# A change to a kernel

A Trainium2 kernel in raw Bass. Each change is traced through the code before it is run; then its result is given, and at the end why.

## The inputs

The reference program's inputs, by name, type and shape:

~~~text
x: float32 [1, 256, 1024]
ctx_4096: float32 [1, 4096, 1024]
L0_xattn_Wq: float32 [1024, 1024]
L0_xattn_bq: float32 [1024]
L0_xattn_Wk: float32 [1024, 1024]
L0_xattn_bk: float32 [1024]
L0_attn_Wq_down: float32 [1024, 128]
L0_attn_Wq_up: float32 [128, 1024]
L0_attn_Wq_rope: float32 [1024, 8192]
L0_attn_Wkv_down: float32 [1024, 128]
L0_attn_Wk_up: float32 [128, 1024]
L0_attn_Wv_up: float32 [128, 1024]
L0_attn_Wk_rope: float32 [1024, 64]
L0_attn_Wo: float32 [1024, 1024]
L0_ffn_W1: float32 [4096, 1024]
L0_ffn_b1: float32 [4096]
L0_ffn_W2: float32 [1024, 4096]
L0_ffn_b2: float32 [1024]
~~~

## The kernel

This version passes the check below. Parts that the changes do not touch are left out, as marked.

~~~python
import math
from contextlib import ExitStack
import concourse.bass as bass
from concourse import mybir
ALU = mybir.AluOpType
ACT = mybir.ActivationFunctionType
AX = mybir.AxisListType
F32 = mybir.dt.float32
F32R = mybir.dt.float32r
BF16 = mybir.dt.bfloat16
F16 = mybir.dt.float16
ds = bass.ds
P = 128
HALF = 512
# ... lines 15 to 30 left out
def f32(ap):
    return ap.bitcast(F32)
# ... lines 33 to 37 left out
def build(nc, x, ctx_in, Wq, bq, Wk, bk, Wqd, Wqu, Wqr, Wkvd, Wku, Wvu, Wkr, Wo, W1, b1, W2, b2, out):
    _, T, D = x.shape
    _, S, _ = ctx_in.shape
    F = W1.shape[0]
    QT, KT = T // P, D // P
    NCTX = S // HALF
# ... lines 44 to 60 left out
    with top:
# ... lines 62 to 65 left out
        bank = [top.enter_context(nc.psum_tensor(f"bank{i}", [P, HALF], F32)) for i in range(8)]
# ... lines 67 to 69 left out
        zero = sb(top, "zero", [P, HALF], F32R)
# ... lines 71 to 78 left out
        act_h = [act_all[:, i, :, :] for i in range(2)]
        act_l = [act_all[:, 2 + i, :, :] for i in range(2)]
# ... lines 81 to 88 left out
        COLS = [slice(h * HALF, (h + 1) * HALF) for h in range(2)]
# ... lines 90 to 109 left out
        def layernorm_part(dve, n, t, j):
            link = Chain(dve, ln_chain, (n * QT + t) * LN_LINKS + j)
            link(dve.bn_stats(stats[:, t, j, :], xr[:, t, j * HALF:(j + 1) * HALF]))
# ... lines 113 to 138 left out
        def y_row_dve(dve, n, t, h, ynat):
            dve.tensor_scalar(ynat[:, t, COLS[h]], xr[:, t, COLS[h]], mv[:, t, 0:1], lnv[:, 6, t:t + 1],
                              ALU.subtract, ALU.mult).then_inc(y_dve, 1)
# ... lines 142 to 163 left out
        with xs:
            WT_h = [sb(xs, f"xa_WT_h{i}", [P, KT, HALF], F32R) for i in range(2)]
            WT_l = [sb(xs, f"xa_WT_l{i}", [P, KT, HALF], F32R) for i in range(2)]
# ... lines 167 to 221 left out
            def query_gpsimd(pool):
# ... lines 223 to 227 left out
                for c in range(2):
                    for j in (2, 3):
                        pool.wait_ge(wk_hi, CH * c + j + 1)
                        pool.tensor_tensor(nat_l(c)[:, j, :], raw(c)[:, j, :], f32(nat_h(c)[:, j, :]),
                                           ALU.subtract).then_inc(wk_pool, 1)
            def main_q(pe, c, jj, between=None):
# ... lines 234 to 236 left out
                for k in range(KT):
                    pe.wait_ge(tb_lo, YT + KT * c + k + 1)
                    last = product(pe, bank[4 + v % 4][:, 0:T],
                                   (WT_h[c][:, k, jj * P:(jj + 1) * P], WT_l[c][:, k, jj * P:(jj + 1) * P]),
                                   (act_h[0][:, k, :], act_l[0][:, k, :]), k == 0, k == KT - 1)
# ... lines 242 to 244 left out
            def query_tensor(pe):
# ... lines 246 to 276 left out
                def wk_products(i, c):
# ... lines 278 to 280 left out
                    for j in range(CH):
# ... lines 282 to 286 left out
                        last = product(pe, bank[4 + v % 4][:, 0:T],
                                       (nat_h(c)[:, j, i * P:(i + 1) * P], nat_l(c)[:, j, i * P:(i + 1) * P]),
                                       (act_h[1][:, r, :], act_l[1][:, r, :]), r == 0, r == KT - 1)
# ... lines 290 to 295 left out
                for r in range(KT):
                    last = product(pe, bank[0][0:1, 0:T], (bk_h[:, r:r + 1], bk_l[:, r:r + 1]),
                                   (act_h[1][:, r, :], act_l[1][:, r, :]), r == 0, r == KT - 1)
# ... lines 299 to 318 left out
            def query_scalar(act):
# ... lines 320 to 328 left out
                def high(u, dst):
                    act.wait_ge(tb_ready, u + 1)
                    act.activation(dst, turned(u)[:, :], ACT.Copy).then_inc(tb_hi, 1)
                def high_q(r):
                    act.wait_ge(ob_ready, r + 1)
                    act.activation(act_h[1][:, r, :], bank[4 + r % 4][:, 0:T], ACT.Identity,
                                   bias=bqc[:, r:r + 1]).then_inc(ob_hi, 1)
                def high_wk(c):
                    landed(act, c, USE_WK)
                    act.wait_ge(ob_ready, CH * (c + 1))
                    for j in range(CH):
                        act.activation(nat_h(c)[:, j, :], raw(c)[:, j, :], ACT.Copy).then_inc(wk_hi, 1)
                for kk in range(YT):
                    high(kk, act_h[0][:, 2 * kk:2 * kk + 2, :].rearrange("p k q -> p (k q)"))
# ... lines 343 to 345 left out
                act.activation(bk_h[:, :], bkc[:, :], ACT.Copy).then_inc(bk_split, 1)
# ... lines 347 to 354 left out
                for i in range(KT):
                    v = KT + i
                    if i >= 4:
                        act.wait_ge(sb_ready, i - 3)
                        act.activation(WT_h[0][:, i - 4, :], bank[i - 4][:, :], ACT.Copy).then_inc(sb_hi, 1)
                    act.wait_ge(ob_ready, v + 1)
                    act.activation(act_h[0][:, i, :], bank[4 + v % 4][:, 0:T], ACT.Copy).then_inc(ob_hi, 1)
            def query_vector(dve):
# ... lines 363 to 377 left out
                def low(u, dst, hi):
                    dve.wait_ge(tb_hi, u + 1)
                    dve.tensor_tensor(dst, turned(u)[:, :], f32(hi), ALU.subtract).then_inc(tb_lo, 1)
                def low_q(r):
                    dve.wait_ge(ob_hi, r + 1)
                    dve.scalar_tensor_tensor(out=act_l[1][:, r, :], in0=bank[4 + r % 4][:, 0:T],
                                             scalar=bqc[:, r:r + 1], in1=f32(act_h[1][:, r, :]),
                                             op0=ALU.add, op1=ALU.subtract).then_inc(ob_lo, 1)
                def low_wk(c):
                    for j in (0, 1):
                        dve.wait_ge(wk_hi, CH * c + j + 1)
                        dve.tensor_tensor(nat_l(c)[:, j, :], raw(c)[:, j, :], f32(nat_h(c)[:, j, :]),
                                          ALU.subtract).then_inc(wk_dve, 1)
                for kk in range(YT):
                    low(kk, act_l[0][:, 2 * kk:2 * kk + 2, :].rearrange("p k q -> p (k q)"),
                        act_h[0][:, 2 * kk:2 * kk + 2, :].rearrange("p k q -> p (k q)"))
# ... lines 394 to 396 left out
                dve.tensor_tensor(bk_l[:, :], bkc[:, :], f32(bk_h[:, :]), ALU.subtract).then_inc(bk_split, 1)
# ... lines 398 to 412 left out
                for i in range(KT):
# ... lines 414 to 419 left out
                    if i >= 4:
                        dve.wait_ge(sb_hi, i - 3)
                        dve.tensor_tensor(WT_l[0][:, i - 4, :], bank[i - 4][:, :], f32(WT_h[0][:, i - 4, :]),
                                          ALU.subtract).then_inc(sb_lo, 1)
                    dve.wait_ge(ob_hi, v + 1)
                    dve.tensor_tensor(act_l[0][:, i, :], bank[4 + v % 4][:, 0:T], f32(act_h[0][:, i, :]),
                                      ALU.subtract).then_inc(ob_lo, 1)
            n_hi, n_dve, n_pool = sem("n_hi"), sem("n_dve"), sem("n_pool")
            def high_rows(act, b, n):
                landed(act, b, n)
                for j in range(CH):
                    act.activation(nat_h(b)[:, j, :], raw(b)[:, j, :], ACT.Copy).then_inc(n_hi, 1)
            def low_rows(eng, c1, b, js, done):
                for j in js:
                    eng.wait_ge(n_hi, c1 * CH + (j + 1))
                    eng.tensor_tensor(nat_l(b)[:, j, :], raw(b)[:, j, :], f32(nat_h(b)[:, j, :]), ALU.subtract).then_inc(done, 1)
# ... lines 436 to 458 left out
            def scores_tensor(pe, first_turn):
# ... lines 460 to 465 left out
                def step(c, b, n_next, ahead, first_turn=None):
                    if ahead:
                        landed(pe, 1 - b, n_next)
                    for k in range(KT):
# ... lines 470 to 476 left out
                        for kk in (2 * (k % 4), 2 * (k % 4) + 1):
                            if first_turn is not None and t == 1 and kk == FIRST_TURN_AT:
                                first_turn(0)
                            pe.wait_ge(sb_lo, c * KT + (kk + 1))
                            last = product(pe, sbank[:, :],
                                           (act_h[0][:, kk, t * P:(t + 1) * P], act_l[0][:, kk, t * P:(t + 1) * P]),
                                           (WT_h[b][:, kk, :], WT_l[b][:, kk, :]), kk == 0, kk == KT - 1)
# ... lines 484 to 494 left out
            def scores_scalar(act, first_exps, first_turned):
                act.sem_inc(s_out, SBANKS)
                def high(b, k, count):
                    act.wait_ge(sb_ready, count)
                    act.activation(WT_h[b][:, k, :], bank[k % 4][:, :], ACT.Copy).then_inc(sb_hi, 1)
                def scores_out(c, b, t):
                    act.wait_ge(s_ready, c * 2 + (2 + t + 1))
                    act.activation(scores[:, t, ds(c * HALF, HALF)], bank[4 + 2 * b + t][:, :],
# ... lines 503 to 526 left out
            def scores_vector(dve, first_low):
                def low(b, k, count):
                    dve.wait_ge(sb_hi, count)
                    dve.tensor_tensor(WT_l[b][:, k, :], bank[k % 4][:, :], f32(WT_h[b][:, k, :]),
                                      ALU.subtract).then_inc(sb_lo, 1)
# ... lines 532 to 535 left out
                def scores_maximum(c, t):
                    dve.wait_ge(s_out, c * 2 + (SBANKS + t + 1))
                    dve.tensor_reduce(cmax[:, t, ds(c, 1)], scores[:, t, ds(c * HALF, HALF)],
# ... lines 539 to 572 left out
            with at:
                prob = [sb(at, f"prob{i}", [P, QT, HALF]) for i in range(2)]
# ... lines 575 to 606 left out
                def attend_tensor(pe):
# ... lines 608 to 622 left out
                    def values(b, t, q, h, start, stop):
                        return product(pe, bank[4 + 2 * q + h][:, :],
                                       (pt_h[b][:, t, q * P:(q + 1) * P], pt_l[b][:, t, q * P:(q + 1) * P]),
                                       (nat_h(b)[:, t, h * HALF:(h + 1) * HALF],
                                        nat_l(b)[:, t, h * HALF:(h + 1) * HALF]), start, stop)
# ... lines 628 to 671 left out
                def attend_scalar(act):
                    def exp(c1, b, q):
                        act.activation(prob[b][:, q, :], scores[:, q, ds(c1 * HALF, HALF)], ACT.Exp,
# ... lines 675 to 682 left out
                    def first_turned(q):
                        act.wait_ge(pt_ready, 2 + q + 1)
                        act.activation(pt_h[0][:, :, q * P:(q + 1) * P], bank[q][:, :].rearrange("p (t k) -> p t k", t=CH),
                                       ACT.Copy).then_inc(pt_hi, 1)
                    def high_row(b, j):
                        act.activation(nat_h(b)[:, j, :], raw(b)[:, j, :], ACT.Copy).then_inc(n_hi, 1)
                    def turned(c1, b):
                        for h in range(2):
                            act.wait_ge(pt_ready, c1 * 2 + (2 + h + 1))
                            act.activation(pt_h[b][:, 2 * h:2 * h + 2, :].rearrange("p t q -> p (t q)"),
                                           bank[2 * b + h][:, :], ACT.Copy).then_inc(pt_hi, 1)
# ... lines 694 to 718 left out
                def attend_vector(dve):
                    dve.sem_inc(pt_lo, 2)
                    def low_p(c1, b):
                        for h in range(2):
                            dve.wait_ge(pt_hi, c1 * 2 + (h + 1))
                            dve.tensor_tensor(pt_l[b][:, 2 * h:2 * h + 2, :].rearrange("p t q -> p (t q)"),
                                              bank[2 * b + h][:, :],
                                              f32(pt_h[b][:, 2 * h:2 * h + 2, :].rearrange("p t q -> p (t q)")),
                                              ALU.subtract).then_inc(pt_lo, 1)
# ... lines 728 to 732 left out
                    def first_low(q):
                        dve.wait_ge(pt_hi, q + 1)
                        own = slice(q * P, (q + 1) * P)
                        dve.tensor_tensor(pt_l[0][:, :, own], bank[q][:, :].rearrange("p (t k) -> p t k", t=CH),
                                          f32(pt_h[0][:, :, own]), ALU.subtract).then_inc(pt_lo, 1)
# ... lines 738 to 758 left out
                    def add_attention(q, h):
                        dve.wait_ge(pv_done, NCTX + 1 + (1 + h if q else 0))
                        link(dve.scalar_tensor_tensor(
                            out=xr[:, q, h * HALF:(h + 1) * HALF], in0=bank[4 + 2 * q + h][:, :],
                            scalar=rden[:, q:q + 1], in1=xr[:, q, h * HALF:(h + 1) * HALF],
# ... lines 764 to 794 left out
        with ml:
# ... lines 796 to 798 left out
            vrest = onat
# ... lines 800 to 804 left out
            def value_part(kt, half, i):
                n = NHEADS // 2
                return V16[:, kt, half * n:(half + 1) * n, i * HEAD:(i + 1) * HEAD]
            def by_head(ap):
                return ap.rearrange("p (n d) -> p n d", d=HEAD)
            con_h = [act_h[1], ring[0][:, KT * GC:2 * KT * GC].bitcast(F32R).rearrange("p (k q) -> p k q", k=KT)]
            con_l = [act_l[1], ring[1][:, KT * GC:2 * KT * GC].bitcast(F32R).rearrange("p (k q) -> p k q", k=KT)]
# ... lines 812 to 814 left out
            yt_ready, yt_hi, yt_lo = sem("yt_ready"), sem("yt_hi"), sem("yt_lo")
            d_hi, d_lo = sem("d_hi"), sem("d_lo")
            e_ready, e_out, kr_hi, kr_lo, k_spread = sem("e_ready"), sem("e_out"), sem("kr_hi"), sem("kr_lo"), sem("k_spread")
            v_ready, v_hi, v_lo = sem("v_ready"), sem("v_hi"), sem("v_lo")
# ... lines 819 to 838 left out
            def split_w(pool, g):
# ... lines 840 to 843 left out
                for i in range(2):
                    pool.wait_ge(w_hi, g * 2 + i + 1)
                    pool.tensor_tensor(half_of(l, i), half_of(r, i), f32(half_of(h, i)), ALU.subtract).then_inc(w_lo, 1)
            SHIFT = 10.0 * math.log(2.0)
            filled, cleared, perm = sem("filled"), sem("cleared"), sem("perm")
            with ExitStack() as pr:
                downs = (down_kr, down_q[:, :, 0:P], down_q[:, :, P:2 * P])
                down_h = sb(pr, "down_h", [P, KT, 3 * P], F32R)
                down_l = sb(pr, "down_l", [P, KT, 3 * P], F32R)
                up_q, up_k, up_v = (sb(pr, n, [P, D]) for n in ("up_q", "up_k", "up_v"))
                by_dim = [sb(pr, f"by_dim_{n}", [P, KT, HEAD, HT]) for n in "qk"]
                cq, ckv = sb(pr, "cq", [P, T]), sb(pr, "ckv", [P, T])
                def spread_keys(sp, b):
                    sp.dma_start(f32(kmix[0:ROPE, b * GROUP:(b + 1) * GROUP, :]),
                                 f32(krope[0:ROPE, 1, :]).unsqueeze(1).to_broadcast([ROPE, GROUP, T])).then_inc(k_spread, 16)
                def content_sync(sp):
                    attended(sp)
                    for dst, w in ((up_q, Wqu), (up_k, Wku), (up_v, Wvu)):
                        sp.dma_start(dst[:, :], w).then_inc(in_up, 16)
                    sp.wait_ge(kr_hi, 2)
                    spread_keys(sp, 0)
                    for i in range(2):
                        sp.wait_ge(con_lo, i + 1)
                        store_tiles(sp, i, slice(0, 1), stored[0])
                def content_gpsimd(pool):
                    attended(pool)
                    y_rows_ready(pool, 1)
                    for b in range(QBUF):
                        pool.memset(f32(qmix[b][ROPE:ROPE + 32, :, :]), 0.0).then_inc(cleared, 1)
                    pool.memset(f32(kmix[ROPE:ROPE + 32, :, :]), 0.0).then_inc(cleared, 1)
                    for b in range(QBUF):
                        pool.tensor_copy(kmix[96:100, b * GROUP:(b + 1) * GROUP, :],
                                         ident[96:100, 96:100].unsqueeze(2).to_broadcast([GROUP, GROUP, T])).then_inc(cleared, 1)
                    pool.wait_ge(cleared, 2 * QBUF + 1)
                    for kt in range(QT):
                        pool.memset(V16[:, kt, :, 3 * HEAD:VW], 1.0).then_inc(filled, 1)
                    pool.wait_ge(filled, 2)
                    split_w(pool, 0)
                def content_tensor(pe):
                    def wait_for_rows():
                        pe.wait_ge(att_chain, 4)
                        keep_warm(pe, 4, 8)
                    transpose_rows(pe, onat, 1, yt_ready, between=wait_for_rows)
# ... lines 887 to 903 stand in the diff
                                pe.wait_ge(kr_lo, 2)
                            for t in range(2):
                                rows = by_dim[i][:, 2 * u + t, :, :].rearrange("p d h -> p (d h)")
                                last = pe.matmul(bank[4 + n % 4][:, t * T:(t + 1) * T], rows, c[:, :], start=True, stop=True)
                            last.then_inc(con_ready, 1)
                    for kt in range(QT):
                        for h in range(2):
                            pe.matmul(bank[2 * kt + h][:, :], ckv[:, kt * P:(kt + 1) * P],
                                      up_v[:, h * HALF:(h + 1) * HALF], start=True, stop=True).then_inc(v_ready, 1)
                def content_scalar(act):
                    def high_down(i):
                        act.activation(down_h[:, :, i * P:(i + 1) * P], downs[i], ACT.Copy).then_inc(d_hi, 1)
                    act.wait_ge(pv_done, NCTX + 3)
                    act.wait_ge(in_down, 64)
# ... lines 918 to 924 stand in the diff
                    for i in (1, 2):
                        high_down(i)
                    act.wait_ge(in_up, 48)
                    for dst, w in zip(by_dim, (up_q, up_k)):
                        act.activation(dst[:, :, :, :], w[:, :].rearrange("p (t h d) -> p t d h", h=HT, d=HEAD), ACT.Copy).then_inc(perm, 1)
                    act.wait_ge(e_ready, 1)
                    for s, rows in enumerate((slice(ROPE, P), slice(0, ROPE))):
                        act.activation(krope[rows, s, :], bank[6][rows, 0:T], ACT.Copy).then_inc(kr_hi, 1)
                    for i, dst in enumerate((cq, ckv)):
                        act.wait_ge(e_ready, i + 2)
                        act.activation(dst[:, :], bank[4 + i][:, 0:T], ACT.Copy).then_inc(e_out, 1)
                    for n in range(KT):
                        u, i = n // 2, n % 2
                        act.wait_ge(con_ready, n + 1)
                        act.activation(con_h[i][:, 2 * u:2 * u + 2, :].rearrange("p k q -> p (k q)"),
                                       bank[4 + n % 4][:, :], ACT.Copy).then_inc(con_hi, 1)
                    for kt in range(QT):
                        for h in range(2):
                            act.wait_ge(v_ready, 2 * kt + h + 1)
                            act.activation(value_part(kt, h, 0), by_head(bank[2 * kt + h][:, :]), ACT.Copy).then_inc(v_hi, 1)
                    load_exp(act, ident[:, 0:1])
                def content_vector(dve):
                    layernorm_factor(dve, 1, 1)
                    layernorm_shift(dve, 1, 1)
                    y_row_dve(dve, 1, 1, 0, onat)
                    def low_down(i):
                        dve.wait_ge(d_hi, i + 1)
# ... lines 952 to 959 stand in the diff
                                          ALU.subtract).then_inc(yt_lo, 1)
                    for i in (1, 2):
                        low_down(i)
                    for s, rows in enumerate((slice(0, ROPE), slice(ROPE, P))):
                        dve.wait_ge(kr_hi, 2)
                        dve.tensor_tensor(krope[rows, s, :], bank[6][rows, 0:T], f32(krope[rows, 1 - s, :]),
                                          ALU.subtract).then_inc(kr_lo, 1)
                    for n in range(KT):
                        u, i = n // 2, n % 2
                        dve.wait_ge(con_hi, n + 1)
                        dve.tensor_tensor(con_l[i][:, 2 * u:2 * u + 2, :].rearrange("p k q -> p (k q)"), bank[4 + n % 4][:, :],
                                          f32(con_h[i][:, 2 * u:2 * u + 2, :].rearrange("p k q -> p (k q)")),
                                          ALU.subtract).then_inc(con_lo, 1)
                    for kt in range(QT):
                        for h in range(2):
                            dve.wait_ge(v_hi, 2 * kt + h + 1)
                            dve.tensor_tensor(by_head(vrest[:, kt, h * HALF:(h + 1) * HALF]), by_head(bank[2 * kt + h][:, :]),
                                              value_part(kt, h, 0), ALU.subtract).then_inc(v_lo, 1)
            ot_hi, ot_lo = sem("ot_hi"), sem("ot_lo")
            rsum = sx2
            q_ready, q_hi, q_cp, q_lo = sem("q_ready"), sem("q_hi"), sem("q_cp"), sem("q_lo")
            mix_ready = [sem(f"mix_ready{b}") for b in range(QBUF)]
            mx_ready, nm_ready, nt_ready, m_row = sem("mx_ready"), sem("nm_ready"), sem("nt_ready"), sem("m_row")
            st_ready, ex_ready, p_hi, p_lo = sem("st_ready"), sem("ex_ready"), sem("p_hi"), sem("p_lo")
            val_mid, val_ready, pv_ready = sem("val_mid"), sem("val_ready"), sem("pv_ready")
            o_staged, o_norm = sem("o_staged"), sem("o_norm")
            o_stored = [sem("o_stored0"), sem("o_stored1")]
            o_loaded, o_sum, o_rec = [sem("o_loaded0"), sem("o_loaded1")], sem("o_sum"), sem("o_rec")
            w1_ready, w1_max, w1_first, w1_left = sem("w1_ready"), sem("w1_max"), sem("w1_first"), sem("w1_left")
            t_ready = sem("t_ready")
            RSQRT = float(HEAD + ROPE) ** -0.5
            def part(tile, i):
                return pv_parts[tile % 2][:, i, :]
            def stage_outputs(dve, g):
                dve.wait_ge(pv_ready, g + 1)
                if g >= 2:
                    dve.wait_ge(o_stored[g % 2], g // 2 * 16)
# ... lines 997 to 1035 left out
            def ot_high(act, i):
                act.wait_ge(o_norm, OT_PARTS[i][-1] + 1)
                act.activation(act_h[1][:, ot_part(i), :], oT[:, ot_part(i), :], ACT.Copy).then_inc(ot_hi, 1)
            def ot_low(dve, tiles):
                dve.wait_ge(ot_hi, ot_part_of(tiles[-1]) + 1)
                own = slice(tiles[0], tiles[-1] + 1)
                dve.tensor_tensor(act_l[1][:, own, :], oT[:, own, :], f32(act_h[1][:, own, :]),
                                  ALU.subtract).then_inc(ot_lo, len(tiles))
            def own_rows(q):
                return slice(q * P, (q + 1) * P)
            def ot_high_last(act, q):
                act.wait_ge(o_norm, LAST + 1 + q)
                act.activation(act_h[1][:, LAST, own_rows(q)], oT[:, LAST, own_rows(q)], ACT.Copy).then_inc(ot_hi, 1)
            def ot_low_last(dve, q):
                dve.wait_ge(ot_hi, len(OT_PARTS) + q)
                dve.tensor_tensor(act_l[1][:, LAST, own_rows(q)], oT[:, LAST, own_rows(q)], f32(act_h[1][:, LAST, own_rows(q)]),
                                  ALU.subtract).then_inc(ot_lo, 1)
            def wo_raw(k):
                return ring[k // 2 % 2][:, (k // 4 * 2 + k % 2) * D:(k // 4 * 2 + k % 2 + 1) * D]
            FIRST = -2
# ... lines 1056 to 1059 left out
            with ExitStack() as hd:
# ... lines 1061 to 1077 left out
                def heads_sync(sp):
# ... lines 1079 to 1103 left out
                    for g in range(FIRST, NG):
# ... lines 1105 to 1108 left out
                        if g == FIRST:
                            next_w(2)
                        if g < FIRST + 2:
                            spread_keys(sp, g - FIRST + 1)
                        if FIRST < g < FIRST + 3:
                            store_tiles(sp, g - FIRST - 1, slice(1, 2), stored_left)
# ... lines 1115 to 1139 left out
                def heads_tensor(pe):
                    def rope_q(g, pair, k0):
# ... lines 1142 to 1146 left out
                        if k0 == 0 and g == 0:
                            pe.wait_ge(v_lo, pair + 1)
# ... lines 1149 to 1151 left out
                        for k in (k0, k0 + 1):
                            last = product(pe, bank[pair][:, 0:T],
                                           (wh[b][:, k, pair * P:(pair + 1) * P], wl[b][:, k, pair * P:(pair + 1) * P]),
                                           (act_h[0][:, k, :], act_l[0][:, k, :]), k == 0, k == KT - 1)
                        if k == KT - 1:
                            last.then_inc(q_ready, 1)
                    def scores_q(g, h):
# ... lines 1159 to 1163 left out
                        if n == 0:
                            pe.wait_ge(v_lo, 2 * QT)
# ... lines 1166 to 1185 left out
                    def scores_k(g, h):
# ... lines 1187 to 1195 left out
                        for kt in range(QT):
                            o = bank[5 + h % 2][:, kt * T:(kt + 1) * T]
                            keys = slice(kt * P, (kt + 1) * P)
# ... lines 1199 to 1201 left out
                    def attend(g):
# ... lines 1203 to 1209 left out
                        steps = [(kt, p) for kt in range(QT) for p in (ph, pl)]
                        for kt, p in steps:
                            for h in range(GROUP):
                                last = pe.matmul(bank[7][h * VW:(h + 1) * VW, 0:T], V16[:, kt, g * GROUP + h, :],
                                                 p[g % 2][:, h, kt, :], start=(kt, p) == steps[0], stop=(kt, p) == steps[-1],
                                                 skip_group_check=True)
                        last.then_inc(pv_ready, 1)
                    def wo_product(k, q, h):
# ... lines 1218 to 1224 left out
                        last = product(pe, bank[2 * q + h][:, :],
                                       (act_h[1][:, k, q * P:(q + 1) * P], act_l[1][:, k, q * P:(q + 1) * P]),
                                       (WO_h[k][:, h * HALF:(h + 1) * HALF], WO_l[k][:, h * HALF:(h + 1) * HALF]),
# ... lines 1228 to 1238 left out
                    for g in range(FIRST, NG - 2):
# ... lines 1240 to 1288 left out
                            for h in range(2):
                                wo_product(k, q, h)
                def scale_w1(act, c, j):
                    act.activation(raw(c)[:, j, :], raw(c)[:, j, :], ACT.Copy,
                                   scale=rw1[:, CH * c + j:CH * c + j + 1]).then_inc(t_ready, 1)
                def heads_scalar(act):
                    def high_wo(k):
                        wo_landed(act, k)
                        act.wait_ge(st_ready, FREE_HIGH[k] * GROUP)
                        act.activation(WO_h[k], wo_raw(k), ACT.Copy).then_inc(wo_hi, 1)
                    def high_q(g, pair):
                        if not valid(g):
                            return
                        act.wait_ge(q_ready, g * 2 + pair + 1)
                        b, h = g % QBUF, 2 * pair
                        act.activation(qq[b][0:ROPE, :, h, :], bank[pair][0:ROPE, 0:T].unsqueeze(1).to_broadcast([ROPE, 2, T]),
                                       ACT.Copy).then_inc(q_hi, 1)
                        act.activation(qmix[b][0:ROPE, h + 1, :], bank[pair][ROPE:P, 0:T], ACT.Copy).then_inc(q_cp, 1)
                        act.activation(qrope[b][ROPE:P, h + 1, :], bank[pair][ROPE:P, 0:T], ACT.Copy).then_inc(q_hi, 1)
                    def max_rows(g):
                        if not valid(g):
                            return
                        act.wait_ge(nt_ready, g + 1)
                        act.activation(qmix[g % QBUF][96:100, :, :],
                                       bank[2][0:GROUP, 0:T].unsqueeze(1).to_broadcast([GROUP, GROUP, T]), ACT.Copy,
                                       bias=SHIFT / RSQRT).then_inc(m_row, 1)
                    def exps(g, h):
                        if not valid(g):
                            return
                        n = g * GROUP + h
                        act.wait_ge(st_ready, n + 1)
                        act.activation(bank[5 + h % 2][:, :], bank[5 + h % 2][:, :], ACT.Exp, scale=RSQRT).then_inc(ex_ready, 1)
                    def high_p(g, h):
                        if not valid(g):
                            return
                        n = g * GROUP + h
                        act.wait_ge(ex_ready, n + 1)
# ... lines 1326 to 1331 stand in the diff
                        exps(g, 1)
# ... lines 1333 to 1338 stand in the diff
                        high_p(g, 2)
                        if g == NG - 2:
                            max_rows(g + 1)
                        exps(g, 3)
                        high_p(g, 3)
                        if g == NG - 2:
                            high_wo(5)
                        else:
                            max_rows(g + 1)
                        if g in OT_AT:
                            ot_high(act, OT_AT[g])
                    for k in (6, 7):
                        high_wo(k)
                    store_outputs(act, NG - 1)
                    ot_high(act, 3)
                    load_outputs(act, NG - 1, range(2, GROUP))
                    act.wait_ge(q1_chain, 2)
                    act.wait_ge(w1_first, 16)
                    for j in range(2):
                        scale_w1(act, 0, j)
                    landed(act, 0, USE_W1)
                    scale_w1(act, 0, 2)
                    for q in range(QT):
                        ot_high_last(act, q)
                    scale_w1(act, 0, 3)
                def heads_vector(dve, link):
                    def maxima(g, h):
                        if valid(g):
                            dve.wait_ge(mx_ready, g * GROUP + h + 1)
                            dve.tensor_reduce(nmax[g % 2][:, :, h:h + 1], bank[3 + h % 2][:, :].rearrange("p (t k) -> p t k", t=QT),
                                              axis=AX.X, op=ALU.max, negate=True).then_inc(nm_ready, 1)
                    def low_q(g, pair):
                        if not valid(g):
                            return
                        dve.wait_ge(q_hi, g * GROUP + 2 * (pair + 1))
                        for s in range(2):
                            h = 2 * pair + s
                            own, other = slice(s * ROPE, (s + 1) * ROPE), slice((1 - s) * ROPE, (2 - s) * ROPE)
                            dve.tensor_tensor(qrope[g % QBUF][other, h, :], bank[pair][own, 0:T], f32(qrope[g % QBUF][own, h, :]),
                                              ALU.subtract).then_inc(q_lo, 1)
                    def low_p(g, h):
                        if valid(g):
                            dve.wait_ge(p_hi, g * GROUP + h + 1)
                            dve.tensor_tensor(pl[g % 2][:, h, :, :].rearrange("p k q -> p (k q)"), bank[5 + h % 2][:, :],
                                              ph[g % 2][:, h, :, :].rearrange("p k q -> p (k q)"), ALU.subtract).then_inc(p_lo, 1)
# ... lines 1384 to 1387 left out
                    for g in range(FIRST, NG):
# ... lines 1389 to 1393 left out
                            ot_low(dve, (OT_LOW_AT[g],))
                        low_p(g, 0)
                        maxima(g + 1, 2)
                        maxima(g + 1, 3)
                        low_p(g, 1)
                        if g == NG - 1:
                            ot_low(dve, (4, 5))
                        low_q(g + 2, 0)
                        low_q(g + 2, 1)
                        low_p(g, 2)
                        if valid(g - 1):
                            stage_outputs(dve, g - 1)
                        if g == NG - 1:
                            add_parts(dve, LAST - 1)
                        low_p(g, 3)
                        if g % 2 == 1 and LATE + (g + 1) // 2 < NF:
                            maximum_w1(LATE + (g + 1) // 2)
                    stage_outputs(dve, NG - 1)
                    invert_sums(dve, LAST - 1)
                    normalise(dve, LAST - 1)
                    dve.wait_ge(w1_max, NF - LATE)
                    link(dve.tensor_scalar(sw1[:, :], am1[:, :], 1.0 / QMAX, TINY_SCALE, ALU.mult, ALU.max))
                    link(dve.reciprocal(rw1[:, :], sw1[:, :]))
                    ot_low(dve, (LAST - 1,))
                    dve.wait_ge(wo_hi, KT - 4)
                    dve.tensor_tensor(WO_l[KT - 1], wo_raw(KT - 1), f32(WO_h[KT - 1]), ALU.subtract).then_inc(wo_dve, 1)
                    outputs_landed(dve, LAST)
                    dve.wait_ge(o_norm, LAST)
                    for q in range(QT):
                        own = own_rows(q)
                        dve.reciprocal(rsum[:, own], part(LAST, 3)[:, own]).then_inc(o_rec, 1)
                        dve.wait_ge(o_sum, LAST * 2 + 2 * (q + 1))
                        dve.wait_ge(o_rec, LAST + 1 + q)
                        dve.tensor_tensor(oT[:, LAST, own], oT[:, LAST, own], rsum[:, own], ALU.mult).then_inc(o_norm, 1)
                        ot_low_last(dve, q)
                def heads_gpsimd(pool):
                    def values():
# ... lines 1431 to 1438 stand in the diff
                        if weights(g + 3):
                            if g + 3 >= 2:
                                pool.wait_ge(q_ready, (g + 2) * 2)
                            else:
                                pool.wait_ge(e_ready, 3)
                            split_w(pool, g + 3)
                        if g == FIRST + 1:
                            values()
                        if g in ADD_AT:
                            add_parts(pool, ADD_AT[g])
                        if g in NORMALISE_AT:
                            normalise(pool, NORMALISE_AT[g])
                    for k in (4, 5, 6):
                        pool.wait_ge(wo_hi, k - 3)
                        pool.wait_ge(st_ready, FREE_LOW[k] * GROUP)
                        pool.tensor_tensor(WO_l[k], wo_raw(k), f32(WO_h[k]), ALU.subtract).then_inc(wo_pool, 1)
                    outputs_landed(pool, LAST)
                    for q in range(QT):
                        own = own_rows(q)
                        o = oT[:, LAST, own]
                        pool.tensor_tensor(o, part(LAST, 0)[:, own], part(LAST, 1)[:, own], ALU.add).then_inc(o_sum, 1)
                        pool.wait_ge(o_sum, LAST * 2 + 2 * q + 1)
                        pool.tensor_tensor(o, o, part(LAST, 2)[:, own], ALU.add).then_inc(o_sum, 1)
        ff = ExitStack()
        with ff:
            hT = sb(ff, "hT", [P, NF, T])
            yT, ym = hT[:, 0:KT, :], hT[:, KT:2 * KT, :]
            runmax, absh = sb(ff, "runmax", [P, T]), sb(ff, "absh", [P, 2, CH, T])
            rnd = [sb(ff, f"rnd{i}", [P, HALF]) for i in range(4)]
            W_all = sb(ff, "W_all", [P, 4, KT, HALF], F32R)
            W_h, W_l = ([W_all[:, 2 * b + i, :, :] for b in range(2)] for i in range(2))
            x2_done = sem("x2_done")
            y3_ready, q1_chain, q1_b, q1_hi, q1_lo = (
                sem(n) for n in ("y3_ready", "q1_chain", "q1_b", "q1_hi", "q1_lo"))
            y_inl, y_masked, m_ready = (sem(n) for n in ("y_inl", "y_masked", "m_ready"))
            m_max = sem("m_max")
            ys_act, ys_dve, ys_ready = (sem(n) for n in ("ys_act", "ys_dve", "ys_ready"))
# ... lines 1476 to 1508 left out
            def copy_factor(act, n, dst):
                act.wait_ge(row_spread, n + 1)
                act.activation(dst[:, :], bank[4][:, T:2 * T], ACT.Copy).then_inc(sx_copied, 1)
# ... lines 1512 to 1614 left out
            def ffn2_scalar(act):
                def scale_rows(c1, b, n, j):
                    if j == 0:
                        landed(act, b, n)
                    act.activation(raw(b)[:, j, :], raw(b)[:, j, :], ACT.Copy,
                                   scale=rw2[:, CH * b + j:CH * b + j + 1]).then_inc(t2_ready, 1)
                def high(c1, k):
                    act.wait_ge(j_rnd, c1 * KT + (4 + k + 1))
                    act.wait_ge(j_done, c1 * KT + (k + 1))
                    act.activation(V_h[:, k, :], rnd[k % 4][:, :], ACT.Copy).then_inc(j_hi, 1)
# ... lines 1625 to 1638 left out
                act.activation(unmag2[:, :], mag2[:, :], ACT.Copy, scale=-1.0).then_inc(unmag_ready, 1)
                act.wait_ge(b_ready, 4 + (NW1 + 1) * KT)
                act.activation(W_h[0][:, KT - 1, :], rnd[(KT - 1) % 4][:, :], ACT.Copy).then_inc(b_hi, 1)
# ... lines 1642 to 1681 left out
            def ffn2_gpsimd(pool):
                pool.sem_inc(j_lo, 4 + KT)
                def low(c1, k):
                    pool.wait_ge(j_hi, c1 * KT + (k + 1))
                    pool.tensor_tensor(V_l[:, k, :], rnd[k % 4][:, :], f32(V_h[:, k, :]), ALU.subtract).then_inc(j_lo, 1)
# ... lines 1687 to 1689 left out
            def ffn2_vector(dve):
# ... lines 1691 to 1697 left out
                def low_h(n):
                    dve.wait_ge(q2_hi, n + 1)
                    dve.scalar_tensor_tensor(out=tile(hq_l, n), in0=tile(hT, n), scalar=mag2[:, ds(n, 1)],
                                             in1=f32(tile(hq_h, n)), op0=ALU.subtract, op1=ALU.subtract).then_inc(q2_lo, 1)
                def rounded(c1, k, nq):
# ... lines 1703 to 1705 left out
                    dve.tensor_scalar(rnd[k % 4][:, :], bank[k % 4][:, :], m, m, ALU.add, ALU.subtract).then_inc(j_rnd, 1)
# ... lines 1707 to 1756 left out
            with nc.Block() as block:
                @block.sync
                def _(sp):
# ... lines 1760 to 1769 left out
                    sp.dma_start(raw(0)[:, :, 0:HALF], w1_t[2][:, :, 0:HALF]).then_inc(w1_left, 16)
                    sp.wait_ge(hb_ready, KT)
                    load(sp, 0, raw(0)[:, :, HALF:], w1_t[2][:, :, HALF:])
# ... lines 1773 to 1784 left out
                def _(pe):
# ... lines 1786 to 1842 left out
                    def first_step():
                        first_turn(4)
                        for k in range(KT):
                            pe.wait_ge(b_lo, 4 + k + 1)
                            pe.wait_ge(q1_lo, k + 1)
                            for j in range(CH):
                                last = product(pe, acc_first(j),
                                               (W_h[0][:, k, j * P:(j + 1) * P], W_l[0][:, k, j * P:(j + 1) * P]),
                                               (act_h[0][:, k, :], act_l[0][:, k, :]), False, k == KT - 1)
# ... lines 1852 to 1864 left out
                    def step(c, b):
                        for slot in range(4 * CH):
# ... lines 1867 to 1873 left out
                            for kk in (2 * part, 2 * part + 1):
                                if j == 0:
                                    pe.wait_ge(b_lo, c * KT + (4 + kk + 1))
                                last = product(pe, acc(j),
                                               (W_h[b][:, kk, j * P:(j + 1) * P], W_l[b][:, kk, j * P:(j + 1) * P]),
                                               (act_h[0][:, kk, :], act_l[0][:, kk, :]), kk == 0, kk == KT - 1)
# ... lines 1880 to 1893 left out
                def _(act):
                    def scale_rows(b, n, j, inverse):
                        if j == 0:
                            landed(act, b, n)
                        act.activation(raw(b)[:, j, :], raw(b)[:, j, :], ACT.Copy, scale=inverse).then_inc(t_ready, 1)
                    def high(c1, b, k):
                        act.wait_ge(b_ready, c1 * KT + (4 + k + 1))
                        act.activation(W_h[b][:, k, :], rnd[k % 4][:, :], ACT.Copy).then_inc(b_hi, 1)
# ... lines 1902 to 1934 left out
                    for kk in range(KT // 2):
                        act.wait_ge(y_inl, kk + 1)
                        for i in range(2):
                            k = 2 * kk + i
                            act.activation(ym[:, k, :], bank[4 + kk][:, i * T:(i + 1) * T], ACT.Copy,
# ... lines 1940 to 1945 left out
                    for h in range(2):
                        act.activation(onat[:, 0, COLS[h]], onat[:, 0, COLS[h]], ACT.Copy,
                                       scale=rowc[:, 2, 0:1]).then_inc(ys_act, 1)
                    for k in range(2):
                        act.wait_ge(q1_b, k + 1)
                        act.activation(act_h[0][:, k, :], yT[:, k, :], ACT.Copy).then_inc(q1_hi, 1)
                    def scale_left(j):
                        if j == 0:
                            act.wait_ge(w1_left, 16)
                        own = raw(0)[:, j, 0:HALF]
                        act.activation(own, own, ACT.Copy, scale=rw1[:, 2 * CH + j:2 * CH + j + 1])
                    def scale_right(j):
                        if j == 0:
                            landed(act, 0, USE_W1 + 1)
                        own = raw(0)[:, j, HALF:]
                        act.activation(own, own, ACT.Copy, scale=rw1[:, 2 * CH + j:2 * CH + j + 1]).then_inc(t_ready, 1)
                    def high_y(p):
                        act.wait_ge(q1_b, 2 * p + 2)
                        act.activation(act_h[0][:, 2 * p:2 * p + 2, :].rearrange("p k q -> p (k q)"), bank[2 + p][:, :],
                                       ACT.Copy).then_inc(q1_hi, 2)
# ... lines 1966 to 1990 left out
                def _(pool):
# ... lines 1992 to 1996 left out
                    def low(c1, b, k):
                        pool.wait_ge(b_hi, c1 * KT + (k + 1))
                        pool.tensor_tensor(W_l[b][:, k, :], rnd[k % 4][:, :], f32(W_h[b][:, k, :]),
                                           ALU.subtract).then_inc(b_lo, 1)
# ... lines 2001 to 2012 left out
                def _(dve):
# ... lines 2014 to 2020 left out
                    def rounded(c1, k, mag):
# ... lines 2022 to 2024 left out
                        dve.tensor_scalar(rnd[k % 4][:, :], bank[k % 4][:, :], m, m, ALU.add, ALU.subtract).then_inc(b_ready, 1)
                    def first_rounded(k):
# ... lines 2027 to 2029 left out
                        dve.tensor_scalar(rnd[k % 4][:, :], bank[FIRST_BANK[k]][:, :], m, m, ALU.add, ALU.subtract).then_inc(b_ready, 1)
# ... lines 2031 to 2067 left out
                    def add_heads(q, h):
                        dve.wait_ge(x2_ready, 2 * q + h + 1)
                        c = slice(h * HALF, (h + 1) * HALF)
# ... lines 2071 to 2091 left out
                    def columns_y(half):
                        for kk in (2 * half, 2 * half + 1):
                            dve.wait_ge(y3_ready, kk + 1)
                            link(dve.tensor_reduce(colmax1[:, 2 * kk:2 * kk + 2], bank[4 + kk][:, :].rearrange("p (k q) -> p k q", k=2),
# ... lines 2096 to 2119 left out
                    def codes_y(p):
                        dve.wait_ge(ys_ready, p + 1)
                        for i in range(2):
                            k = 2 * p + i
                            turned = bank[2 + p][:, i * T:(i + 1) * T]
                            dve.tensor_scalar(turned if p else yT[:, k, :], turned, mag1[:, k:k + 1],
                                              mag1[:, k:k + 1], ALU.add, ALU.subtract).then_inc(q1_b, 1)
                    def low_y(p):
                        dve.wait_ge(q1_hi, 2 * p + 2)
                        dve.tensor_tensor(act_l[0][:, 2 * p:2 * p + 2, :].rearrange("p k q -> p (k q)"), bank[2 + p][:, :],
                                          f32(act_h[0][:, 2 * p:2 * p + 2, :].rearrange("p k q -> p (k q)")),
                                          ALU.subtract).then_inc(q1_lo, 2)
                    first_rounded(2)
                    codes_y(0)
                    for k in range(2):
                        dve.wait_ge(q1_hi, k + 1)
                        dve.tensor_tensor(act_l[0][:, k, :], yT[:, k, :], f32(act_h[0][:, k, :]), ALU.subtract).then_inc(q1_lo, 1)
# ... lines 2137 to 2173 left out
~~~

## The check

Each version is built for the chip and then run in the instruction-level simulator with its race detector on. The run must end, and the outputs must be finite and agree with the reference within bounds. A version can fail by a data race, a semaphore race, a deadlock, NaN or inf, wrong values, a read of memory that it has not written, or a refusal by the build. The simulator fills memory that was never written with NaN and refuses most reads of bytes that still belong to an earlier tile. The race detector takes semaphore waits and drains, with what follows from them, as order. Queue order serves between TensorE's matmuls and transposes, except in the row-tile case below; on another engine it does not order a compute instruction's write after an earlier compute instruction's read, whatever the distance. It also counts as data races, when nothing orders them, two engines on one PSUM bank and 32-partition quadrant, reads included; two matmuls from different row tiles of one tiling mode into one bank and quadrant; and two Pool instructions in which different Q7 cores both read or both write the same 16 partitions, the cores being counted from each operand's start partition. A wait on an engine's compute instruction covers its earlier compute instructions. Most reads of SBUF or PSUM bytes last written under another tensor's name are refused, padding included.

## Change 1, to the kernel above

~~~diff
--- before.py
+++ after.py
@@ -887,17 +887,17 @@
                     for i in range(3):
                         for k in range(KT):
                             pe.wait_ge(d_lo, i + 1)
-                            pe.wait_ge(yt_lo, k // 2 + 1)
+                            pe.wait_ge(yt_lo, min(k + 1, k // 2 + 2))
                             last = product(pe, bank[(6, 4, 5)[i]][:, 0:T],
                                            (down_h[:, k, i * P:(i + 1) * P], down_l[:, k, i * P:(i + 1) * P]),
                                            (act_h[0][:, k, :], act_l[0][:, k, :]), k == 0, k == KT - 1)
                         last.then_inc(e_ready, 1)
                     pe.wait_ge(in_up, 48)
-                    pe.wait_ge(e_out, 2)
                     for u in range(KT // 2):
                         for i, c in enumerate((cq, ckv)):
                             n = 2 * u + i
                             pe.wait_ge(perm, i + 1)
+                            pe.wait_ge(e_out, i + 1)
                             if n >= 4:
                                 pe.wait_ge(con_lo, n - 3)
                             elif n == 2:
@@ -918,7 +918,10 @@
                     high_down(0)
                     layernorm_root(act, 1, 1)
                     y_row_act(act, 1, 1, 1, onat)
-                    for kk in range(KT // 2):
+                    act.wait_ge(yt_ready, 1)
+                    for k in range(2):
+                        act.activation(act_h[0][:, k, :], bank[0][:, k * T:(k + 1) * T], ACT.Copy).then_inc(yt_hi, 1)
+                    for kk in range(1, KT // 2):
                         act.wait_ge(yt_ready, kk + 1)
                         act.activation(act_h[0][:, 2 * kk:2 * kk + 2, :].rearrange("p k q -> p (k q)"),
                                        bank[kk][:, :], ACT.Copy).then_inc(yt_hi, 1)
@@ -952,8 +955,12 @@
                         dve.tensor_tensor(down_l[:, :, i * P:(i + 1) * P], downs[i],
                                           f32(down_h[:, :, i * P:(i + 1) * P]), ALU.subtract).then_inc(d_lo, 1)
                     low_down(0)
-                    for kk in range(KT // 2):
-                        dve.wait_ge(yt_hi, kk + 1)
+                    for k in range(2):
+                        dve.wait_ge(yt_hi, k + 1)
+                        dve.tensor_tensor(act_l[0][:, k, :], bank[0][:, k * T:(k + 1) * T], f32(act_h[0][:, k, :]),
+                                          ALU.subtract).then_inc(yt_lo, 1)
+                    for kk in range(1, KT // 2):
+                        dve.wait_ge(yt_hi, kk + 2)
                         dve.tensor_tensor(act_l[0][:, 2 * kk:2 * kk + 2, :].rearrange("p k q -> p (k q)"),
                                           bank[kk][:, :],
                                           f32(act_h[0][:, 2 * kk:2 * kk + 2, :].rearrange("p k q -> p (k q)")),
@@ -1326,6 +1333,12 @@
                         if g >= 2:
                             act.wait_ge(pv_ready, g - 1)
                         act.activation(ph[g % 2][:, h, :, :].rearrange("p k q -> p (k q)"), bank[5 + h % 2][:, :], ACT.Copy).then_inc(p_hi, 1)
+                    def value_mids():
+                        for kt in range(QT):
+                            for h in range(2):
+                                act.wait_ge(v_lo, 2 * kt + h + 1)
+                                act.activation(value_part(kt, h, 1), by_head(vrest[:, kt, h * HALF:(h + 1) * HALF]),
+                                               ACT.Copy).then_inc(val_mid, 1)
                     for g in range(FIRST, NG):
                         exps(g, 0)
                         high_p(g, 0)
@@ -1333,6 +1346,8 @@
                         high_q(g + 2, 0)
                         high_p(g, 1)
                         high_q(g + 2, 1)
+                        if g == FIRST:
+                            value_mids()
                         if g == NG - 2:
                             high_wo(4)
                         exps(g, 2)
@@ -1431,8 +1446,6 @@
                         for kt in range(QT):
                             for h in range(2):
                                 r = by_head(vrest[:, kt, h * HALF:(h + 1) * HALF])
-                                pool.wait_ge(v_lo, 2 * kt + h + 1)
-                                pool.tensor_copy(value_part(kt, h, 1), r).then_inc(val_mid, 1)
                                 pool.wait_ge(val_mid, 2 * kt + h + 1)
                                 pool.tensor_tensor(value_part(kt, h, 2), r, value_part(kt, h, 1), ALU.subtract).then_inc(val_ready, 1)
                     for g in range(FIRST, NG):
~~~

### Trace

1. The hunks, in order.
- PE, `content_tensor`: the `yt_lo` threshold before each product becomes `min(k + 1, k // 2 + 2)`. `pe.wait_ge(e_out, 2)` before the `u` loop becomes `pe.wait_ge(e_out, i + 1)` inside it. Touches act_h[0], act_l[0], banks 4 to 7, cq and ckv.
- ACT, `content_scalar`: the bank 0 copy into act_h[0][:, 0:2, :] is cut into two activations, one per k, each raising `yt_hi`. Banks 1 to 3 keep one each.
- DVE, `content_vector`: the bank 0 subtraction is cut the same way, with `yt_hi` thresholds k + 1, then kk + 2 for kk = 1 to 3.
- ACT, `heads_scalar`: a new `value_mids()` writes `value_part(kt, h, 1)` from vrest and raises `val_mid`, called at g == FIRST.
- Pool, `values()`: the `v_lo` wait and the `tensor_copy` go. The `val_mid` wait and the subtraction stay.

2. Sizes. A bank is [P, 512] F32. `act_h[0][:, 2 * kk:2 * kk + 2, :]` flattened matches `bank[kk][:, :]`, so 2T = 512 and T = 256. Two HALF columns make a row of xr, so D = 1024, KT = 8 and KT // 2 = 4. QT = T // P = 2. The new slices `bank[0][:, k * T:(k + 1) * T]` are columns 0:256 and 256:512, both inside bank 0, over all 128 partitions.

3. Do the new `yt_lo` thresholds match the new counts? DVE raises `yt_lo` twice for k = 0, 1 and once each for kk = 1, 2, 3, five in all. PE waits for 1, 2, 3, 3, 4, 4, 5, 5 at k = 0 to 7. At k = 2 count 3 is the kk = 1 subtraction, covering k = 2, 3. At k = 7 count 5 is kk = 3. Every index is covered, and no threshold exceeds 5.

4. Do the `yt_hi` thresholds match? ACT raises 1 and 2 for bank 0, then 3, 4, 5 for banks 1, 2, 3. DVE waits for 1 and 2, then kk + 2 = 3, 4, 5. As counts and as data for act_h[0], these agree.

5. Does splitting `e_out` let PE overwrite a bank too soon? The products use `bank[(6, 4, 5)[i]]`, so cq comes from bank 4 and ckv from bank 5. ACT copies cq and raises `e_out` to 1, then copies ckv and raises it to 2. At n = 0, PE waits for `e_out` 1, reads cq and writes bank 4, already copied out. ACT may be reading bank 5 then, which is another bank. At n = 1 it waits for 2 and writes bank 5. At n = 2 it writes bank 6, and `elif n == 2:` leads to `pe.wait_ge(kr_lo, 2)`, after both DVE reads of bank 6. The last trips only repeat `e_out` waits already met. The later `up_v` products read ckv after that too. This split is ordered.

6. What does the bank 0 split do at the bank level? ACT now issues:
`act.activation(act_h[0][:, k, :], bank[0][:, k * T:(k + 1) * T], ACT.Copy).then_inc(yt_hi, 1)` for k = 0 and then k = 1. The only wait before them in that block is `act.wait_ge(yt_ready, 1)`. DVE issues `dve.wait_ge(yt_hi, 1)`, then a `tensor_tensor` reading `bank[0][:, 0:256]`.
With `yt_hi` at 1, ACT's first copy is complete, but its second, reading `bank[0][:, 256:512]`, is just starting. DVE's first subtraction reads columns 0:256 of the same bank in the same four quadrants. Does the disjointness of the columns save it? No: the Trainium skill's PSUM page states that two different engines touching one bank × quadrant at once collide, ScalarE read with VectorE read included, even at disjoint columns.

7. Is there any other order between ACT k = 1 and DVE k = 0? ACT's second activation follows the first on its queue with no wait on DVE. DVE's earlier instruction is `low_down(0)`, which waits only on `d_hi` 1, raised by ACT's `high_down(0)` before `layernorm_root`. Nothing there mentions ACT's k = 1 copy. DVE's wait for `yt_hi` 2 comes after the first subtraction, so it orders only the second. PE is no bridge: its `yt_lo` waits come after DVE, and ACT does not wait on them there. The pair is unordered in both directions. DVE could be held late by `low_down(0)`, but that is timing and not order for a detector that takes semaphore waits.

8. Was that pair ordered before? Before, a single ACT read of bank 0 raised `yt_hi` to 1 and DVE then read bank 0, so the reads were in sequence. The kernel keeps the same discipline for `krope`: both ACT reads of bank 6 finish (`kr_hi` 2) before DVE reads bank 6. In `low_q`, `q_hi` must reach the third activation of the pair, which covers all of ACT's bank reads. The new split breaks that ordering only for bank 0. Banks 1 to 3 still have one ACT read each, finished before the matching DVE read.

9. Does `value_mids()` add a fault? It waits for `v_lo` 1 to 4, raised at the end of `content_vector` after `v_hi` from ACT's own `content_scalar`, all earlier on those queues. So no cycle is seen through it. Source vrest and destination V16 are both SBUF, legal for an activation, and the part 1 slice is disjoint from part 0 and from the memset at `3 * HEAD:VW`. ACT raises `val_mid` 1 to 4 in the order (0,0), (0,1), (1,0), (1,1).

10. Does removing Pool's `v_lo` wait expose vrest or V16? Pool waits `val_mid` ≥ 2kt + h + 1, which follows ACT's wait on the same `v_lo` count, so DVE's write of vrest is covered by that chain. Part 1 is written before Pool reads it. Both engines may read vrest together, but that is SBUF and only reading. `val_ready` still follows part 2. The waits in `attend` are left out; the printed chain still puts parts 1 and 2 before `val_ready`.

11. Reuse of bank 0 afterwards: `v_ready` products write bank 0 only after PE has waited for `yt_lo` 5 and then the content work, so all of DVE's bank 0 reads are finished. That place closes.

12. Weighing. The counts, the `e_out` split and the move of the middle value part hold. The bank 0 split leaves ACT's k = 1 read and DVE's k = 0 read in one bank and all four quadrants without order, whatever the schedule. The check counts such a pair as a data race, reads included. It is met in the content phase, before the heads begin. The forecast is a PSUM bank race between ScalarE and VectorE on bank 0.

Verdict before the run: it fails with a data race (chance of passing: 3 in 100).

### Result

The version failed with a data race.

~~~text
PsumBankConflict: PSUM bank conflict (core 0): DVE READ(bank0) and the earlier Activation READ(bank0) both use PSUM bank 0, partitions 0-31, and nothing orders them: the earlier instruction is Activation instruction #207 and engine DVE is only synchronized with Activation instructions through #206.
Prior Instruction I-8980 : ACT Activation out=[dt.float32r@act_all_set+256:[[8192, 128], [1, 256]]] in=[dt.float32@bank0_set+256:[[512, 128], [1, 256]], 0, 1, 0] func=ActivationFunctionType.Copy  update:S[yt_hi]++1
Current Instruction I-12169 : DVE TensorTensor wait:S[yt_hi]>=1 out=[dt.float32r@act_all_set+4096:[[8192, 128], [1, 256]]] in=[dt.float32@bank0_set:[[512, 128], [1, 256]], dt.float32@act_all_set:[[8192, 128], [1, 256]]] op=AluOpType.subtract  update:S[yt_lo]++1
~~~

## Trying a fix

Steps 6 and 7 found it: Activation #207 is the k = 1 read of bank 0 (+256), and DVE, waiting for `yt_hi` 1, is ordered only through #206, the k = 0 copy. DVE's first read must wait for `yt_hi` 2.

~~~diff
--- before.py
+++ after.py
@@ -957,5 +957,5 @@
                     low_down(0)
                     for k in range(2):
-                        dve.wait_ge(yt_hi, k + 1)
+                        dve.wait_ge(yt_hi, 2)
                         dve.tensor_tensor(act_l[0][:, k, :], bank[0][:, k * T:(k + 1) * T], f32(act_h[0][:, k, :]),
                                           ALU.subtract).then_inc(yt_lo, 1)
~~~

Both ScalarE reads of bank 0 now finish before the first VectorE read, while the two subtractions still raise `yt_lo` separately, so its counts 1 to 5 and the PE thresholds stand. ScalarE waits for nothing from these subtractions, so no cycle arises. The main risk is a second fault behind the first: `value_mids()` writes V16 and reads vrest on another engine, and some users of those bytes are left out. The printed waits cover it. Chance of passing: 88 in 100.

The patched version passed the check.

The run confirms the cure and that the rest of the change passes beside it, though it was not run on a chip. The patch gives up the overlap of DVE's k = 0 subtraction with ACT's k = 1 copy; the split `yt_lo` counts stay. "ScalarE waits for nothing from these subtractions" holds only for the copies: PE's products wait for `yt_lo`, and ACT later has `act.wait_ge(e_ready, 1)`. "The printed waits cover it" cannot speak for left-out users.

## Why change 1 failed

The deciding rule, in the check and in the Trainium skill's PSUM page, is that two engines must be ordered per bank × quadrant, reads included. Before the change, one full-bank ACT copy raised `yt_hi` once, so DVE's wait covered ACT's only read of bank 0 in that sequence.

A chip is exposed too: the page reports ScalarE-read against VectorE-read at disjoint columns raising `PSUM_COLLISION`, with colliding reads mostly returning wrong data, when the accesses overlap. Whether the two reads overlap in this kernel on a chip was not tested.

The trace in hindsight. Steps 6 and 7 decided it, and the message names the pair they found.

Step 10 could not check the left-out `attend` lines. The patched version keeps the `e_out` split and `value_mids()` and passes, which settles those doubts for the simulator.

To carry over. When one engine's access to a PSUM bank is split into pieces that each raise a semaphore, check that another engine released by an early piece is ordered against the later pieces wherever both touch the same bank and share a quadrant, reads included; disjoint columns do not separate them.
